# A change to a kernel

A Trainium2 kernel in Tile. Each change is traced through the code before it is run; then its result is given, and at the end why.

## The inputs

From the reference program:

~~~python
kernel_name = 'mk_adaln_d1_jaxref_r4_555c22'
~~~

The reference program's inputs, by name, type and shape:

~~~text
L0_attn_x: float32 [4, 512, 512]
L0_attn_Wq: float32 [512, 2048]
L0_attn_bq: float32 [2048]
L0_attn_Wk: float32 [512, 2048]
L0_attn_bk: float32 [2048]
L0_attn_Wv: float32 [512, 2048]
L0_attn_bv: float32 [2048]
L0_attn_Wo: float32 [2048, 512]
L0_attn_bo: float32 [512]
L0_ffn_gate_weight: float32 [8, 512]
L0_ffn_w_gate: float32 [8, 352, 512]
L0_ffn_w_up: float32 [8, 352, 512]
L0_ffn_w_down: float32 [8, 512, 352]
L0_ffn_sw_gate: float32 [704, 512]
L0_ffn_sw_up: float32 [704, 512]
L0_ffn_sw_down: float32 [512, 704]
L0_c: float32 [4, 512]
L0_wmod: float32 [512, 3072]
~~~

## The kernel

This version passes the check below. Parts that the changes do not touch are left out, as marked.

~~~python
from contextlib import ExitStack
import concourse.bass as bass
import concourse.tile as tile
from concourse import mybir
from concourse._compat import with_exitstack
from concourse.masks import make_causal_mask, make_identity
F32 = mybir.dt.float32
AF = mybir.ActivationFunctionType
ALU = mybir.AluOpType
AX = mybir.AxisListType
PSUM = bass.MemoryType.PSUM
P = 128
B, S, D = 4, 512, 512
H, DH = 16, 128
NE, F, NSH = 8, 352, 2
NC = D // P
NTB = S // P
GH = 2
NG = H // GH
QT = S // H
FCH = [(0, 128), (128, 128), (256, 96)]
FS = NSH * F
SCH = [(i * P, min(P, FS - i * P)) for i in range(-(-FS // P))]
EW = 2 * NC * F + len(FCH) * D
SW = 2 * NC * FS + len(SCH) * D
EGU = 2 * NC * F
TOPK = 2
CAP = B * S
NT = TOPK * B * S // P + NE - 1
NFILL = 5
NROW = NE * CAP + (NE - 1) * P
I32 = mybir.dt.int32
MASKED = -3.0e38
EPS = 1e-5
SA, CA, GA, SB, CB, GB = range(6)
@with_exitstack
def adaln_block_kernel(
    ctx: ExitStack,
    tc: tile.TileContext,
    x: bass.AP,
    wq: bass.AP,
    wk: bass.AP,
    wv: bass.AP,
    wo: bass.AP,
    bq: bass.AP,
    bk: bass.AP,
    bv: bass.AP,
    bo: bass.AP,
    cond: bass.AP,
    wmod: bass.AP,
    router: bass.AP,
    wexp: bass.AP,
    wshr: bass.AP,
    out: bass.AP,
):
    nc = tc.nc
    qscale = DH**-0.5
# ... lines 58 to 63 stand in the diff
    make_identity(nc, ident)
    cmask = const.tile([P, P], F32, name="cmask")
    make_causal_mask(nc, cmask, mask_val=MASKED)
    ones = const.tile([P, P], F32, name="ones")
    nc.gpsimd.memset(ones, 1.0)
    before = const.tile([P, P], F32, name="before")
    nc.gpsimd.affine_select(
        out=before,
        in_=ones,
        compare_op=ALU.is_gt,
        fill=0.0,
        base=0,
        pattern=[[1, P]],
        channel_multiplier=-1,
    )
    rank = const.tile([P, NE], F32, name="rank")
    slot0 = const.tile([P, NE], F32, name="slot0")
    full = const.tile([P, B * NTB], F32, name="full")
    ltri = const.tile([P, NE, NE], F32, name="ltri")
    tileno = const.tile([P, NT], F32, name="tileno")
    nc.gpsimd.memset(ltri, 0.0)
    for e in range(NE):
        nc.gpsimd.memset(rank[:, e : e + 1], float(NE - e))
        nc.gpsimd.memset(slot0[:, e : e + 1], float(CAP * e))
        nc.gpsimd.memset(ltri[:, e, : e + 1], 1.0)
    for k in range(B * NTB):
        nc.gpsimd.memset(full[:, k : k + 1], float(k * P))
    for i in range(NT):
        nc.gpsimd.memset(tileno[:, i : i + 1], float(i))
    nothing = const.tile([P, P], F32, name="nothing")
    nc.gpsimd.memset(nothing, 0.0)
    dram = ctx.enter_context(tc.tile_pool(name="dram", bufs=1, space=bass.MemoryType.DRAM))
    xs = dram.tile([NROW, D], F32, name="xs")
    ys = dram.tile([NT * P, D], F32, name="ys")
    cT = const.tile([P, NC, B], F32, name="cT")
    nc.sync.dma_start(out=cT, in_=cond)
    xres = const.tile([P, B * NTB, D], F32, name="xres")
    hT = const.tile([P, NC, B * S], F32, name="hT")
# ... lines 102 to 110 stand in the diff
    at = const.tile([P, B * NTB, NE], F32, name="at")
    seen = const.tile([P, B * NTB + 1, NE], F32, name="seen")
    nc.gpsimd.memset(seen[:, 0, :], 0.0)
    def load_x(b):
        nc.sync.dma_start(
# ... lines 116 to 174 stand in the diff
            nc.vector.bn_stats(st, xres[:, b * NTB + t, :])
            nc.vector.bn_aggr(mv[:, t, :], st)
        rstd = small.tile([P, NTB], F32, tag="rstd", name=f"rstd_{n}_{b}")
        nc.vector.tensor_scalar_add(rstd, mv[:, :, 1], EPS)
        nc.vector.reciprocal(rstd, rstd)
        nc.scalar.activation(rstd, rstd, AF.Sqrt)
        xh = work.tile([P, NTB, D], F32, tag="xh", bufs=1, name=f"xh_{n}_{b}")
        for t in range(NTB):
            nc.vector.tensor_scalar(
                xh[:, t, :],
                xres[:, b * NTB + t, :],
                mv[:, t, 0:1],
                rstd[:, t : t + 1],
# ... lines 188 to 200 stand in the diff
                nc.tensor.transpose(
                    pt[:, t * P : (t + 1) * P], xh[:, t, c * P : (c + 1) * P], ident
                )
            dst = hT[:, c, b * S : (b + 1) * S]
            if n == 2:
                nc.scalar.copy(dst, pt)
            else:
# ... lines 208 to 219 stand in the diff
        def t8(tag):
            return small.tile([P, NTB, NE], F32, tag=tag, bufs=2, name=f"{tag}_{b}")
        def t1(tag):
            return small.tile([P, NTB], F32, tag=tag, bufs=2, name=f"{tag}_{b}")
        pl = bank("pt", f"prt_{b}")[:, : NTB * NE].rearrange("p (t e) -> p t e", e=NE)
        for t in range(NTB):
            for c in range(NC):
                nc.tensor.matmul(
                    pl[:, t, :],
                    lhsT=hT[:, c, b * S + t * P : b * S + (t + 1) * P],
                    rhs=gwT[:, c, :],
                    start=(c == 0),
                    stop=(c == NC - 1),
                )
        sc, red = t8("sc"), t1("red")
        nc.vector.tensor_copy(sc, pl)
        nc.vector.tensor_reduce(red, sc, AX.X, ALU.max)
        nc.vector.tensor_tensor(sc, sc, bc(red), ALU.subtract)
        nc.scalar.activation(sc, sc, AF.Exp)
        nc.vector.tensor_reduce(red, sc, AX.X, ALU.add)
        nc.vector.reciprocal(red, red)
        nc.vector.tensor_tensor(sc, sc, bc(red), ALU.mult)
        blks = slice(b * NTB, (b + 1) * NTB)
        def top(k):
            best, first = t1(f"m{k}"), t1(f"f{k}")
            hot = hots[k][:, blks, :]
            nc.vector.tensor_reduce(best, sc, AX.X, ALU.max)
            nc.vector.tensor_tensor(hot, sc, bc(best), ALU.is_equal)
            nc.vector.tensor_tensor(
                hot, hot, rank.unsqueeze(1).to_broadcast([P, NTB, NE]), ALU.mult
            )
            nc.vector.tensor_reduce(first, hot, AX.X, ALU.max)
            nc.vector.tensor_tensor(hot, hot, bc(first), ALU.is_equal)
            return best, hot
        m1, hot1 = top(0)
        nc.vector.scalar_tensor_tensor(
# ... lines 256 to 261 stand in the diff
            k = b * NTB + t
            nc.vector.tensor_add(seen[:, k + 1, :], seen[:, k, :], hit[:, t, :])
        pr = bank("pt", f"prk_{b}")[:, : NTB * NE]
        nc.tensor.matmul(
            pr, lhsT=before, rhs=hit.rearrange("p t e -> p (t e)"), start=True, stop=False
        )
        nc.tensor.matmul(
            pr,
            lhsT=ones,
            rhs=seen[:, blks, :].rearrange("p t e -> p (t e)"),
            start=False,
            stop=True,
        )
        nc.vector.tensor_tensor(
            at[:, blks, :],
            pr.rearrange("p (t e) -> p t e", e=NE),
            slot0.unsqueeze(1).to_broadcast([P, NTB, NE]),
            ALU.add,
        )
        for k, hot in ((0, hot1), (1, hot2)):
            mine, slot = t8("mine"), t1("slot")
            nc.vector.tensor_mul(mine, hot, at[:, blks, :])
            nc.vector.tensor_reduce(slot, mine, AX.X, ALU.add)
            nc.vector.tensor_copy(slots[k][:, blks], slot)
            for t in range(NTB):
                sent = nc.gpsimd.indirect_dma_start(
                    out=xs,
                    out_offset=bass.IndirectOffsetOnAxis(
                        ap=slots[k][:, b * NTB + t : b * NTB + t + 1], axis=0
                    ),
                    in_=xh[:, t, :],
                    in_offset=None,
# ... lines 294 to 305 stand in the diff
        def over(a, n):
            return a.unsqueeze(1).to_broadcast([P, n, a.shape[1]])
        def each(a, n):
            return a.unsqueeze(2).to_broadcast([P, a.shape[1], n])
        pn = bank("pt", "pn")[:, :NE]
        nc.tensor.matmul(pn, lhsT=ones, rhs=seen[:, B * NTB, :], start=True, stop=True)
        count = t("count", NE)
        nc.vector.tensor_copy(count, pn)
        begun = t("begun", NE, B * NTB)
        nc.vector.tensor_tensor(
            begun, each(count, B * NTB), over(full, NE), ALU.is_gt
        )
        tiles = t("tiles", NE)
        nc.vector.tensor_reduce(tiles, begun, AX.X, ALU.add)
        upto = t("upto", NE, NE)
        nc.vector.tensor_tensor(upto, ltri, over(tiles, NE), ALU.mult)
        ends = t("ends", NE)
        nc.vector.tensor_reduce(ends, upto, AX.X, ALU.add)
        past = t("past", NT, NE)
        nc.vector.tensor_tensor(past, each(tileno, NE), over(ends, NT), ALU.is_ge)
        which = t("which", NT)
        nc.vector.tensor_reduce(which, past, AX.X, ALU.add)
        nc.vector.tensor_scalar_min(which, which, float(NE - 1))
        expert_of = t("expert_of", NT, dt=I32)
        nc.vector.tensor_copy(expert_of, which)
        step = t("step", NE)
        nc.vector.tensor_scalar(
            step, tiles, float(-P), float(CAP), op0=ALU.mult, op1=ALU.add
        )
        nc.vector.tensor_tensor(past, past, over(step, NT), ALU.mult)
        nc.vector.tensor_reduce(which, past, AX.X, ALU.add)
        nc.vector.scalar_tensor_tensor(
            which, tileno, float(P), which, op0=ALU.mult, op1=ALU.add
        )
        row_of = t("row_of", NT, dt=I32)
        nc.vector.tensor_copy(row_of, which)
        move = t("move", NE)
        nc.vector.tensor_sub(move, ends, tiles)
        nc.vector.scalar_tensor_tensor(
            move, move, float(P), slot0, op0=ALU.mult, op1=ALU.subtract
        )
        nc.vector.tensor_add(at, at, over(move, B * NTB))
        rows = []
        for k in range(TOPK):
            mine, row, found = t("mine", B * NTB, NE), t("row", B * NTB), t(f"rows{k}", B * NTB, dt=I32)
            nc.vector.tensor_mul(mine, hots[k], at)
            nc.vector.tensor_reduce(row, mine, AX.X, ALU.add)
            nc.vector.tensor_copy(found, row)
            rows.append(found)
        return expert_of, row_of, rows
    wqp = right.enter_context(tc.tile_pool(name="wq", bufs=1, side="right"))
    wq_sb = wqp.tile([P, NC, H * DH], F32, name="wq_sb")
    att = left.enter_context(tc.tile_pool(name="att", bufs=2))
    ga_bc = att.tile([P, B, D], F32, tag="ga_bc", bufs=1, name="ga_bc")
    def load_group(g):
        cols = slice(g * GH * DH, (g + 1) * GH * DH)
        wk_g = att.tile([P, NC, GH * DH], F32, tag="wk_g", name=f"wk_{g}")
        wv_g = att.tile([P, NC, GH * DH], F32, tag="wv_g", name=f"wv_{g}")
        wo_g = att.tile([P, GH, D], F32, tag="wo_g", name=f"wo_{g}")
        nc.sync.dma_start(out=wk_g, in_=wk[:, cols].rearrange("(c p) n -> p c n", p=P))
        nc.sync.dma_start(out=wv_g, in_=wv[:, cols].rearrange("(c p) n -> p c n", p=P))
        nc.sync.dma_start(out=wo_g, in_=wo[cols, :].rearrange("(h p) n -> p h n", p=P))
        return wk_g, wv_g, wo_g
    def project_q(g):
        qT = att.tile([P, B, GH * QT, H], F32, tag="qT", bufs=1, name=f"qT_{g}")
        for j in range(H):
            pq = bank("pj", f"pq_{g}_{j}")[:, : B * GH * QT]
            for c in range(NC):
                rows = hT[:, c, :].rearrange("p (b s) -> p b s", b=B)
                nc.tensor.matmul(
                    pq,
                    lhsT=wq_sb[:, c, j * DH : (j + 1) * DH],
                    rhs=rows[:, :, g * GH * QT : (g + 1) * GH * QT],
                    start=(c == 0),
                    stop=(c == NC - 1),
                )
            nc.vector.tensor_scalar(
                qT.rearrange("p b t j -> p (b t) j")[:, :, j],
                pq,
                bqT[:, j : j + 1],
                qscale,
                op0=ALU.add,
                op1=ALU.mult,
            )
        return qT.rearrange("p b t j -> p b (t j)")
    def project_v(g, b, wv_g):
        v = att.tile([P, NTB, GH * DH], F32, tag="v", name=f"v_{g}_{b}")
        for s2 in range(NTB // 2):
            pv = bank("pj", f"pv_{g}_{b}_{s2}")
            for s in range(2):
                for c in range(NC):
                    t0 = b * S + (2 * s2 + s) * P
                    nc.tensor.matmul(
                        pv[:, s * 256 : (s + 1) * 256],
# ... lines 400 to 402 left out
                        stop=(c == NC - 1),
                    )
            nc.scalar.copy(
                v[:, 2 * s2 : 2 * s2 + 2, :].rearrange("p s d -> p (s d)"), pv
            )
        return v
    QO = [i * (i + 1) // 2 * P for i in range(NTB)]
    KO = [0, 512, 896, 1152]
    def scores(g, b, hl, qT, wk_g):
        h = g * GH + hl
        pk = bank("pj", f"pk_{h}_{b}")
        for c in range(NC):
            nc.tensor.matmul(
                pk,
                lhsT=wk_g[:, c, hl * DH : (hl + 1) * DH],
                rhs=hT[:, c, b * S : (b + 1) * S],
                start=(c == 0),
                stop=(c == NC - 1),
            )
        kT = att.tile([P, S], F32, tag="kT", name=f"kT_{h}_{b}")
        nc.scalar.activation(kT, pk, AF.Identity, bias=bkT[:, h : h + 1])
        prob = att.tile([P, 10 * P], F32, tag="prob", name=f"prob_{h}_{b}")
        rsum = small.tile([P, NTB], F32, tag="rsum", name=f"rsum_{h}_{b}")
        for i in range(NTB):
            n = (i + 1) * P
            ps = bank("ps", f"ps_{h}_{b}_{i}")
            q0 = hl * S + i * P
            nc.tensor.matmul(
                ps[:, :n],
                lhsT=qT[:, b, q0 : q0 + P],
                rhs=kT[:, :n],
                start=True,
                stop=True,
            )
            nc.vector.tensor_add(ps[:, n - P : n], ps[:, n - P : n], cmask)
            nmax = small.tile([P, 1], F32, tag="nmax", name=f"nmax_{h}_{b}_{i}")
            nc.vector.tensor_reduce(nmax, ps[:, :n], AX.X, ALU.max, negate=True)
            nc.scalar.activation(
                prob[:, QO[i] : QO[i] + n],
                ps[:, :n],
                AF.Exp,
                bias=nmax,
                accum_out=rsum[:, i : i + 1],
            )
        nc.vector.reciprocal(rsum, rsum)
        for i in range(NTB):
            blk = prob[:, QO[i] : QO[i] + (i + 1) * P]
            nc.vector.tensor_scalar_mul(blk, blk, rsum[:, i : i + 1])
        return prob
    def attend(g, b, hl, prob, v):
        h = g * GH + hl
        probT = att.tile([P, 10 * P], F32, tag="probT", name=f"probT_{h}_{b}")
        for js in ((0,), (1,), (2, 3)):
            pt = bank("pt", f"ppt_{h}_{b}_{js[0]}")
            at = 0
            for j in js:
                for i in range(j, NTB):
                    nc.tensor.transpose(
                        pt[:, at : at + P],
                        prob[:, QO[i] + j * P : QO[i] + (j + 1) * P],
                        ident,
                    )
                    at += P
            dst = probT[:, KO[js[0]] : KO[js[0]] + at]
            if js[0] == 0:
                nc.vector.tensor_copy(dst, pt[:, :at])
            else:
                nc.scalar.copy(dst, pt[:, :at])
        po = bank("po", f"po_{h}_{b}")
        for j in range(NTB):
            nc.tensor.matmul(
                po[:, j * P :],
                lhsT=v[:, j, hl * DH : (hl + 1) * DH],
                rhs=probT[:, KO[j] : KO[j] + (NTB - j) * P],
                start=(j == 0),
                stop=(j == NTB - 1),
            )
        oT = att.tile([P, S], F32, tag="oT", bufs=3, name=f"oT_{h}_{b}")
        nc.scalar.activation(oT, po, AF.Identity, bias=bvT[:, h : h + 1])
        return oT
# ... lines 483 to 498 stand in the diff
            nc.vector.tensor_mul(gy, py, ga_bc[:, b, :])
            xt = xres[:, b * NTB + t, :]
            nc.gpsimd.tensor_add(xt, xt, gy)
# ... lines 502 to 510 stand in the diff
        if hl == GH - 1:
            project_out(g, b, state.pop("oT"), wo_g)
    pending = None
    norm_next = None
    shp = None
    for g in range(NG):
        wk_g, wv_g, wo_g = group
        if g + 1 < NG:
            group = load_group(g + 1)
        if 1 <= g <= NFILL:
            n = NROW // P // NFILL
            nc.sync.dma_start(
                out=xs[(g - 1) * n * P : g * n * P, :].rearrange(
                    "(p n) (c w) -> p (n c) w", p=P, w=P
                ),
                in_=nothing.unsqueeze(1).to_broadcast([P, n * NC, P]),
            )
        qT = project_q(g)
        if g == NG - 1:
            right.close()
            shp = right.enter_context(
                tc.tile_pool(name="shared", bufs=1, side="right")
            )
            ws = shp.tile([P, 2 * NC * FS], F32, name="ws")
            nc.sync.dma_start(out=ws, in_=wshr[:, : 2 * NC * FS])
        for b in range(B):
            v = project_v(g, b, wv_g)
            for hl in range(GH):
                prob = scores(g, b, hl, qT, wk_g)
                if pending is not None:
# ... lines 541 to 558 stand in the diff
        pu = bank("ps", f"pup_{b}_{k}")
        for w, ps in enumerate((pg, pu)):
            for c in range(NC):
                nc.tensor.matmul(
                    ps[:fn, :],
                    lhsT=sgu[:, w, c, f0 : f0 + fn],
                    rhs=hT[:, c, b * S : (b + 1) * S],
# ... lines 566 to 594 stand in the diff
    def other(i):
        if i < 2:
            return {}
        return dict(
            cond=expert[i] != expert[i - 2]
        )
    def load_in(i):
        expert[i] = e = nc.sync.value_load(
            expert_of[0:1, i : i + 1], min_val=0, max_val=NE - 1
        )
        nc.sync.dma_start(
            out=wgu[i % 2],
# ... lines 607 to 612 stand in the diff
        return xt
    def load_down(i):
        e = expert[i]
        nc.sync.dma_start(
            out=wdn[i % 2],
            in_=wexp[bass.ds(e, 1), :, EGU:].rearrange("o p w -> p (o w)"),
            **other(i),
        )
    def tile_in(i, xt):
        pt = bank("pt", f"pxt_{i}")
        for c in range(NC):
            nc.tensor.transpose(
                pt[:, c * P : (c + 1) * P], xt[:, c * P : (c + 1) * P], ident
            )
        xT = moe.tile([P, NC, P], F32, tag="xT", name=f"xT_{i}")
        nc.vector.tensor_copy(xT.rearrange("p c s -> p (c s)"), pt)
        return xT
    def tile_hidden(i, xT):
        pg = bank("pj", f"pgt_{i}")
        pu = bank("ps", f"put_{i}")
        for k, ps in enumerate((pg, pu)):
            for c in range(NC):
                at = (k * NC + c) * F
                nc.tensor.matmul(
                    ps[:, :F],
                    lhsT=xT[:, c, :],
                    rhs=wgu[i % 2][:, at : at + F],
                    start=(c == 0),
                    stop=(c == NC - 1),
                )
        sg = moe.tile([P, F], F32, tag="tsg", name=f"tsg_{i}")
        nc.scalar.activation(sg, pg[:, :F], AF.Silu)
        ht = moe.tile([P, F], F32, tag="ht", name=f"ht_{i}")
        nc.vector.tensor_mul(ht, sg, pu[:, :F])
        return ht
    def tile_turn(i, ht):
        pt = bank("pt", f"pht_{i}")
        for k, (f0, fn) in enumerate(FCH):
            nc.tensor.transpose(pt[:fn, k * P : (k + 1) * P], ht[:, f0 : f0 + fn], ident)
        hT_t = moe.tile([P, len(FCH), P], F32, tag="hTt", name=f"hTt_{i}")
        nc.vector.tensor_copy(
            hT_t[:, 0:2, :].rearrange("p k s -> p (k s)"), pt[:, : 2 * P]
        )
        nc.scalar.copy(hT_t[:96, 2, :], pt[:96, 2 * P : 3 * P])
        return hT_t
    def tile_down(i, hT_t):
        py = bank("po", f"pyt_{i}")
        for k, (_, fn) in enumerate(FCH):
            nc.tensor.matmul(
                py,
                lhsT=hT_t[:fn, k, :],
                rhs=wdn[i % 2][:fn, k * D : (k + 1) * D],
# ... lines 665 to 729 stand in the diff
    import numpy as np
    import concourse.bacc as bacc
    from concourse.bass_utils import run_bass_kernel_spmd
    a = {k.removeprefix("L0_"): np.asarray(v) for k, v in inputs.items()}
    def per_head(v):
        return v.reshape(H, DH).T
    def by_chunk(w):
        e, k, n = w.shape
        c = -(-k // P)
        full = np.zeros((e, c * P, n), w.dtype)
        full[:, :k] = w
        return full.reshape(e, c, P, n).transpose(0, 2, 1, 3).reshape(e, P, c * n)
    def chunked(w):
        return w.T.reshape(NC, P, w.shape[0]).transpose(1, 0, 2)
    given = {
        "x": a["attn_x"],
        "wq": a["attn_Wq"],
        "wk": a["attn_Wk"],
        "wv": a["attn_Wv"],
        "wo": a["attn_Wo"],
        "bq": per_head(a["attn_bq"]),
        "bk": per_head(a["attn_bk"]),
        "bv": per_head(a["attn_bv"]),
        "bo": a["attn_bo"].reshape(1, D),
        "cond": chunked(a["c"]),
        "wmod": a["wmod"],
        "router": chunked(a["ffn_gate_weight"]),
        "wexp": np.concatenate(
            [
                by_chunk(a["ffn_w_gate"].transpose(0, 2, 1)),
                by_chunk(a["ffn_w_up"].transpose(0, 2, 1)),
                by_chunk(a["ffn_w_down"].transpose(0, 2, 1)),
            ],
            axis=2,
        ),
        "wshr": np.concatenate(
            [
                by_chunk(a["ffn_sw_gate"].T[None]),
                by_chunk(a["ffn_sw_up"].T[None]),
                by_chunk(a["ffn_sw_down"].T[None]),
            ],
            axis=2,
        )[0],
    }
    nc = bacc.Bacc("TRN2", target_bir_lowering=False, num_devices=1)
    arrays, args = {}, []
    for name, v in given.items():
        v = np.ascontiguousarray(v)
        arrays[f"in_{name}_dram"] = v
        args.append(
            nc.dram_tensor(
                f"in_{name}_dram", v.shape, mybir.dt.from_np(v.dtype), kind="ExternalInput"
            ).ap()
        )
    args.append(nc.dram_tensor("out_0_dram", (B, S, D), F32, kind="ExternalOutput").ap())
    with tile.TileContext(nc) as tc:
        adaln_block_kernel(tc, *args)
    r = run_bass_kernel_spmd(nc, [arrays], core_ids=[0])
    return r.results[0]["out_0_dram"]
~~~

## The check

Each version is built for the chip and then run in the instruction-level simulator with its race detector on. The run must end, and the outputs must be finite and agree with the reference within bounds. A version can fail by a data race, a semaphore race, a deadlock, NaN or inf, wrong values, a read of memory that it has not written, or a refusal by the build. The simulator fills memory that was never written with NaN and refuses most reads of bytes that still belong to an earlier tile. Tile gives a tile its slot at its first write; tiles of one tag take their slots in the order in which the code first writes them, while other ready work may be reordered; a deadlock over slots is found when the kernel is built.

## Change 1, to the kernel above

~~~diff
--- before.py
+++ after.py
@@ -58,6 +58,7 @@
     const = ctx.enter_context(tc.tile_pool(name="const", bufs=1))
     psum = ctx.enter_context(tc.tile_pool(name="psum", bufs=2, space=PSUM))
     small = ctx.enter_context(tc.tile_pool(name="small", bufs=4))
+    work = ctx.enter_context(tc.tile_pool(name="work", bufs=2))
     def bank(tag, name):
         return psum.tile([P, 512], F32, tag=tag, name=name)
     ident = const.tile([P, P], F32, name="ident")
@@ -102,9 +103,8 @@
     bqT = const.tile([P, H], F32, name="bqT")
     bkT = const.tile([P, H], F32, name="bkT")
     bvT = const.tile([P, H], F32, name="bvT")
-    bo_row = const.tile([1, D], F32, name="bo_row")
     gwT = const.tile([P, NC, NE], F32, name="gwT")
-    mod = const.tile([P, 6, NC, B], F32, name="mod")
+    mod = const.tile([P, 2, NC, B], F32, name="mod")
     hots = [const.tile([P, B * NTB, NE], F32, name=f"hots_{k}") for k in range(TOPK)]
     cw = [const.tile([P, B * NTB], F32, name=f"cw_{k}") for k in range(TOPK)]
     slots = [const.tile([P, B * NTB], I32, name=f"slots_{k}") for k in range(TOPK)]
@@ -116,59 +116,65 @@
             out=xres[:, b * NTB : (b + 1) * NTB, :],
             in_=x[b].rearrange("(t p) d -> p t d", p=P),
         )
-    def gate_rows(dst, sec, b):
-        pg = bank("pj", f"pg_{sec}_{b}")
+    mod_rows = dram.tile([6, B, D], F32, name="mod_rows")
+    cs = small.tile([P, NC, B], F32, tag="cs", bufs=1, name="cs")
+    nc.scalar.activation(cs, cT, AF.Silu)
+    def load_wmod(pool, tag, sec):
+        wm = pool.tile([P, NC, D], F32, tag=tag, bufs=1, name=f"wm_{sec}")
+        nc.sync.dma_start(
+            out=wm,
+            in_=wmod[:, sec * D : (sec + 1) * D].rearrange("(c p) n -> p c n", p=P),
+        )
+        return wm
+    def modulate(sec, wm):
+        pm = bank("pj", f"pm_{sec}")[:B, :]
         for c in range(NC):
-            rep = small.tile([P, P], F32, tag="rep", name=f"rep_{sec}_{b}_{c}")
-            nc.vector.tensor_scalar_mul(rep, ones, mod[:, sec, c, b : b + 1])
             nc.tensor.matmul(
-                pg[:, c * P : (c + 1) * P], lhsT=rep, rhs=ident, start=True, stop=True
-            )
-        nc.scalar.copy(dst, pg)
-    with tc.tile_pool(name="wmod", bufs=2) as wmp:
-        cs = small.tile([P, NC, B], F32, tag="cs", name="cs")
-        nc.scalar.activation(cs, cT, AF.Silu)
-        for n, sec in enumerate((SA, CA, GA, SB, CB, GB)):
-            wm = wmp.tile([P, NC, D], F32, tag="wm", name=f"wm_{sec}")
-            nc.sync.dma_start(
-                out=wm,
-                in_=wmod[:, sec * D : (sec + 1) * D].rearrange("(c p) n -> p c n", p=P),
-            )
-            if n < B:
-                load_x(n)
-            pm = bank("pj", f"pm_{sec}")
-            for m in range(NC):
-                for c in range(NC):
-                    nc.tensor.matmul(
-                        pm[:, m * B : (m + 1) * B],
-                        lhsT=wm[:, c, m * P : (m + 1) * P],
-                        rhs=cs[:, c, :],
-                        start=(c == 0),
-                        stop=(c == NC - 1),
-                    )
-            dst = mod[:, sec].rearrange("p m b -> p (m b)")
-            pv = pm[:, : NC * B]
-            if sec in (CA, CB):
-                nc.vector.tensor_scalar_add(dst, pv, 1.0)
-            elif sec in (SA, SB):
-                nc.vector.tensor_copy(dst, pv)
-            else:
-                g = small.tile([P, NC * B], F32, tag="g", name=f"g_{sec}")
-                nc.vector.tensor_copy(g, pv)
-                sgn = small.tile([P, NC * B], F32, tag="sgn", name=f"sgn_{sec}")
-                nc.vector.tensor_scalar(sgn, g, 0.0, 2.0, op0=ALU.is_ge, op1=ALU.mult)
-                neg = small.tile([P, NC * B], F32, tag="neg", name=f"neg_{sec}")
-                nc.vector.tensor_scalar_mul(neg, g, -1.0)
-                nc.vector.tensor_max(g, g, neg)
-                nc.vector.tensor_scalar_max(g, g, 0.25)
-                nc.vector.tensor_scalar_add(sgn, sgn, -1.0)
-                nc.vector.tensor_mul(dst, sgn, g)
-    for dst, src in ((bqT, bq), (bkT, bk), (bvT, bv), (bo_row, bo), (gwT, router)):
+                pm, lhsT=cs[:, c, :], rhs=wm[:, c, :], start=(c == 0), stop=(c == NC - 1)
+            )
+        row = work.tile([B, D], F32, tag="gy", name=f"row_{sec}")
+        if sec in (CA, CB):
+            nc.vector.tensor_scalar_add(row, pm, 1.0)
+        elif sec in (SA, SB):
+            nc.vector.tensor_copy(row, pm)
+        else:
+            sgn = work.tile([B, D], F32, tag="gy", name=f"sgn_{sec}")
+            nc.vector.tensor_scalar(sgn, pm, 0.0, 2.0, op0=ALU.is_ge, op1=ALU.mult)
+            nc.vector.tensor_scalar_mul(row, pm, -1.0)
+            nc.vector.tensor_max(row, row, pm)
+            nc.vector.tensor_scalar_max(row, row, 0.25)
+            nc.vector.tensor_scalar_add(sgn, sgn, -1.0)
+            nc.vector.tensor_mul(row, row, sgn)
+        if sec in (SA, CA):
+            pt = bank("pt", f"pmt_{sec}")
+            for c in range(NC):
+                nc.tensor.transpose(
+                    pt[:, c * B : (c + 1) * B], row[:, c * P : (c + 1) * P], ident[:B, :B]
+                )
+            nc.vector.tensor_copy(
+                mod[:, sec].rearrange("p c b -> p (c b)"), pt[:, : NC * B]
+            )
+        else:
+            nc.sync.dma_start(out=mod_rows[sec], in_=row)
+    def spread(dst, sec, b=None):
+        if b is None:
+            src = mod_rows[sec].unsqueeze(0).to_broadcast([P, B, D])
+        else:
+            src = mod_rows[sec, b : b + 1, :].to_broadcast([P, D])
+        nc.sync.dma_start(out=dst, in_=src)
+    with tc.tile_pool(name="wmod", bufs=1) as wmp:
+        first = [load_wmod(wmp, "wm0", SA)]
+        load_x(0)
+        first.append(load_wmod(wmp, "wm1", CA))
+        for b in range(1, B):
+            load_x(b)
+        modulate(SA, first[0])
+        modulate(CA, first[1])
+    for dst, src in ((bqT, bq), (bkT, bk), (bvT, bv), (gwT, router)):
         nc.sync.dma_start(out=dst, in_=src)
     right = ExitStack()
     left = ExitStack()
-    work = left.enter_context(tc.tile_pool(name="work", bufs=2))
-    def layer_norm(b, scale_sec, shift_sec, n, shp=None):
+    def normed(b, n):
         mv = small.tile([P, NTB, 2], F32, tag="mv", name=f"mv_{n}_{b}")
         for t in range(NTB):
             st = small.tile([P, 6], F32, tag="st", name=f"st_{n}_{b}_{t}")
@@ -188,13 +194,8 @@
                 op0=ALU.subtract,
                 op1=ALU.mult,
             )
-        if n == 2:
-            rows = shp.tile([P, 2, D], F32, tag="rows", name=f"rows_{b}")
-            gate_rows(rows[:, 0, :], scale_sec, b)
-            gate_rows(rows[:, 1, :], shift_sec, b)
-            for t in range(NTB):
-                nc.vector.tensor_mul(xh[:, t, :], xh[:, t, :], rows[:, 0, :])
-                nc.gpsimd.tensor_add(xh[:, t, :], xh[:, t, :], rows[:, 1, :])
+        return xh
+    def turn(b, n, xh):
         for c in range(NC):
             pt = bank("pt", f"pln_{n}_{b}_{c}")
             for t in range(NTB):
@@ -208,12 +209,18 @@
                 nc.vector.tensor_scalar(
                     dst,
                     pt,
-                    mod[:, scale_sec, c, b : b + 1],
-                    mod[:, shift_sec, c, b : b + 1],
+                    mod[:, CA, c, b : b + 1],
+                    mod[:, SA, c, b : b + 1],
                     op0=ALU.mult,
                     op1=ALU.add,
                 )
-        return xh
+    def by_rows(b, shp, xh):
+        rows = [shp.tile([P, D], F32, tag=f"rows{k}", name=f"rows{k}_{b}") for k in range(2)]
+        spread(rows[0], CB, b)
+        spread(rows[1], SB, b)
+        for t in range(NTB):
+            nc.vector.tensor_mul(xh[:, t, :], xh[:, t, :], rows[0])
+            nc.gpsimd.tensor_add(xh[:, t, :], xh[:, t, :], rows[1])
     def bc(a):
         return a.unsqueeze(2).to_broadcast([P, NTB, NE])
     def route(b, xh):
@@ -256,6 +263,13 @@
             sc, hot1, -2.0, sc, op0=ALU.mult, op1=ALU.add
         )
         m2, hot2 = top(1)
+        den = t1("den")
+        nc.vector.tensor_add(den, m1, m2)
+        nc.vector.tensor_scalar_add(den, den, 1e-20)
+        nc.vector.reciprocal(den, den)
+        nc.vector.tensor_mul(cw[0][:, blks], m1, den)
+        nc.vector.tensor_mul(cw[1][:, blks], m2, den)
+        yield
         hit = t8("hit")
         nc.vector.tensor_add(hit, hot1, hot2)
         for t in range(NTB):
@@ -294,12 +308,7 @@
                 )
                 tc.declare_no_dep(sent.ins, group="sent", reason="no two tokens share a slot")
                 tc.add_to_no_dep_group("sent", sent.ins)
-        den = t1("den")
-        nc.vector.tensor_add(den, m1, m2)
-        nc.vector.tensor_scalar_add(den, den, 1e-20)
-        nc.vector.reciprocal(den, den)
-        nc.vector.tensor_mul(cw[0][:, blks], m1, den)
-        nc.vector.tensor_mul(cw[1][:, blks], m2, den)
+        yield
     def plan_tiles(shp):
         def t(tag, *dims, dt=F32):
             return shp.tile([P, *dims], dt, tag=tag, name=tag)
@@ -483,16 +492,12 @@
     def project_out(g, b, oTs, wo_g):
         for t in range(NTB):
             py = bank("po", f"py_{g}_{b}_{t}")
-            if g == 0:
-                nc.tensor.matmul(
-                    py, lhsT=ones[0:1, :], rhs=bo_row, start=True, stop=False
-                )
             for hl in range(GH):
                 nc.tensor.matmul(
                     py,
                     lhsT=oTs[hl][:, t * P : (t + 1) * P],
                     rhs=wo_g[:, hl, :],
-                    start=(g > 0 and hl == 0),
+                    start=(hl == 0),
                     stop=(hl == GH - 1),
                 )
             gy = work.tile([P, D], F32, tag="gy", name=f"gy_{g}_{b}_{t}")
@@ -502,9 +507,19 @@
     group = load_group(0)
     nc.sync.dma_start(out=wq_sb, in_=wq.rearrange("(c p) n -> p c n", p=P))
     for b in range(B):
-        layer_norm(b, CA, SA, 1)
+        turn(b, 1, normed(b, 1))
+    modulate(GA, load_wmod(work, "xh", GA))
+    spread(ga_bc, GA)
+    bo_bc = work.tile([P, D], F32, tag="gbo", name="bo_bc")
+    nc.sync.dma_start(out=bo_bc, in_=bo.to_broadcast([P, D]))
     for b in range(B):
-        gate_rows(ga_bc[:, b, :], GA, b)
+        gbo = work.tile([P, D], F32, tag="gbo", name=f"gbo_{b}")
+        nc.gpsimd.tensor_mul(gbo, bo_bc, ga_bc[:, b, :])
+        for t in range(NTB):
+            xt = xres[:, b * NTB + t, :]
+            nc.gpsimd.tensor_add(xt, xt, gbo)
+    for sec in (SB, CB, GB):
+        modulate(sec, load_wmod(work, "xh", sec))
     state = {}
     def second_half(g, b, hl, prob, v, wo_g):
         state.setdefault("oT", []).append(attend(g, b, hl, prob, v))
@@ -541,18 +556,17 @@
                     second_half(*pending)
                 pending = (g, b, hl, prob, v, wo_g)
                 if g == NG - 1 and hl == 1 and b > 0:
-                    route(b - 1, layer_norm(b - 1, CB, SB, 2, shp))
+                    xh = normed(b - 1, 2)
+                    by_rows(b - 1, shp, xh)
+                    turn(b - 1, 2, xh)
+                    for _ in route(b - 1, xh):
+                        pass
     second_half(*pending)
-    route(B - 1, layer_norm(B - 1, CB, SB, 2, shp))
-    expert_of, row_of, rows = plan_tiles(shp)
     left.close()
     moe = left.enter_context(tc.tile_pool(name="moe", bufs=2, reuse_waits="tile"))
     gb_bc = moe.tile([P, B, D], F32, tag="gb_bc", bufs=1, name="gb_bc")
-    for b in range(B):
-        gate_rows(gb_bc[:, b, :], GB, b)
     sgu = ws.rearrange("p (w c f) -> p w c f", w=2, c=NC)
     sdn = moe.tile([P, len(SCH), D], F32, tag="sdn", bufs=1, name="sdn")
-    nc.scalar.dma_start(out=sdn.rearrange("p k d -> p (k d)"), in_=wshr[:, 2 * NC * FS :])
     def shared_hidden(b, k):
         f0, fn = SCH[k]
         pg = bank("pj", f"pga_{b}_{k}")
@@ -566,29 +580,28 @@
                     start=(c == 0),
                     stop=(c == NC - 1),
                 )
-        sg = moe.tile([P, S], F32, tag="sg", name=f"sg_{b}_{k}")
+        sg = work.tile([P, S], F32, tag="gbo", name=f"sg_{b}_{k}")
         nc.scalar.activation(sg[:fn, :], pg[:fn, :], AF.Silu)
-        hid = moe.tile([P, S], F32, tag="hid", bufs=3, name=f"hid_{b}_{k}")
+        hid = moe.tile([P, S], F32, tag="hid", bufs=len(SCH) + 1, name=f"hid_{b}_{k}")
         nc.vector.tensor_mul(hid[:fn, :], sg[:fn, :], pu[:fn, :])
         return hid
-    sums = {}
-    def shared_down(b, k, hid):
-        fn = SCH[k][1]
+    def shared_down(b, hids):
         for t in range(NTB):
-            if k == 0:
-                sums[t] = bank("po" if t % 2 else "pt", f"pd_{b}_{t}")
-            nc.tensor.matmul(
-                sums[t],
-                lhsT=hid[:fn, t * P : (t + 1) * P],
-                rhs=sdn[:fn, k, :],
-                start=(k == 0),
-                stop=(k == len(SCH) - 1),
-            )
-            if k == len(SCH) - 1:
-                bt = b * NTB + t
-                sy = moe.tile([P, D], F32, tag="sy", name=f"sy_{bt}")
-                nc.vector.tensor_mul(sy, sums.pop(t), gb_bc[:, b, :])
-                nc.gpsimd.tensor_add(xres[:, bt, :], xres[:, bt, :], sy)
+            pd = bank("po", f"pd_{b}_{t}")
+            for k, (_, fn) in enumerate(SCH):
+                nc.tensor.matmul(
+                    pd,
+                    lhsT=hids[k][:fn, t * P : (t + 1) * P],
+                    rhs=sdn[:fn, k, :],
+                    start=(k == 0),
+                    stop=(k == len(SCH) - 1),
+                )
+            bt = b * NTB + t
+            sy = work.tile([P, D], F32, tag="gy", name=f"sy_{bt}")
+            nc.vector.tensor_mul(sy, pd, gb_bc[:, b, :])
+            nc.gpsimd.tensor_add(xres[:, bt, :], xres[:, bt, :], sy)
+            if b >= half:
+                finish(bt)
     wgu = [moe.tile([P, EGU], F32, tag=f"wgu{j}", bufs=1, name=f"wgu{j}") for j in range(2)]
     wdn = [moe.tile([P, EW - EGU], F32, tag=f"wdn{j}", bufs=1, name=f"wdn{j}") for j in range(2)]
     expert = {}
@@ -607,6 +620,7 @@
             in_=wexp[bass.ds(e, 1), :, :EGU].rearrange("o p w -> p (o w)"),
             **other(i),
         )
+    def load_rows(i):
         r = nc.sync.value_load(row_of[0:1, i : i + 1], min_val=0, max_val=NROW - P)
         xt = moe.tile([P, D], F32, tag="xt", bufs=3, name=f"xt_{i}")
         nc.sync.dma_start(out=xt, in_=xs[bass.ds(r, P), :])
@@ -665,65 +679,101 @@
                 start=(k == 0),
                 stop=(k == len(FCH) - 1),
             )
-        yt = moe.tile([P, D], F32, tag="yt", bufs=3, name=f"yt_{i}")
+        yt = moe.tile([P, D], F32, tag="yt", name=f"yt_{i}")
         nc.scalar.copy(yt, py)
         return yt
     def keep(i, yt):
         nc.sync.dma_start(out=ys[i * P : (i + 1) * P, :], in_=yt)
-    def shared(bs):
-        last = None
-        for b in bs:
-            for k in range(len(SCH)):
-                hid = shared_hidden(b, k)
-                if last is not None:
-                    shared_down(*last)
-                last = (b, k, hid)
-        shared_down(*last)
     half = B // 2
-    shared(range(half))
-    with tc.manual_schedule(engines={mybir.EngineType.SP}):
-        xts = {0: load_in(0)}
+    def finish(bt):
+        b, t = divmod(bt, NTB)
+        nc.sync.dma_start(out=out[b, t * P : (t + 1) * P, :], in_=xres[:, bt, :])
+    y_sb = []
+    def fetch(n, bt):
+        if not y_sb:
+            y_sb.append(work.tile([P, 2, TOPK, D], F32, tag="xh", bufs=1, name="y_sb"))
+        y = y_sb[0][:, n % 2]
+        for k in range(TOPK):
+            nc.gpsimd.indirect_dma_start(
+                out=y[:, k, :],
+                out_offset=None,
+                in_=ys,
+                in_offset=bass.IndirectOffsetOnAxis(ap=rows[k][:, bt : bt + 1], axis=0),
+            )
+    def combine(n, bt):
+        b = bt // NTB
+        y1, y2 = (y_sb[0][:, n % 2, k, :] for k in range(TOPK))
+        nc.vector.tensor_scalar_mul(y1, y1, cw[0][:, bt : bt + 1])
+        nc.vector.scalar_tensor_tensor(
+            y2, y2, cw[1][:, bt : bt + 1], y1, op0=ALU.mult, op1=ALU.add
+        )
+        nc.vector.tensor_mul(y2, y2, gb_bc[:, b, :])
+        nc.gpsimd.tensor_add(xres[:, bt, :], xres[:, bt, :], y2)
+        if b < half:
+            finish(bt)
+    ENG = mybir.EngineType
+    with tc.manual_schedule(engines={ENG.PE, ENG.DVE, ENG.Activation, ENG.SP}):
+        nc.sync.dma_start(
+            out=sdn.rearrange("p k d -> p (k d)"), in_=wshr[:, 2 * NC * FS :]
+        )
+        spread(gb_bc, GB)
+        steps = [(b, k) for b in range(B) for k in range(len(SCH))]
+        first, rest = steps[: len(steps) // 2], steps[len(steps) // 2 :]
+        hids = {b: [] for b in range(B)}
+        def shared(b, k):
+            hids[b].append(shared_hidden(b, k))
+            if k == 0 and b % half > 0:
+                shared_down(b - 1, hids.pop(b - 1))
+        for n, step in enumerate(first):
+            shared(*step)
+            if n == 0:
+                xh = normed(B - 1, 2)
+                by_rows(B - 1, shp, xh)
+            elif n == 2:
+                turn(B - 1, 2, xh)
+            elif n == 3:
+                routing = route(B - 1, xh)
+                next(routing)
+            elif n == 5:
+                next(routing)
+                expert_of, row_of, rows = plan_tiles(shp)
+            elif n == 7:
+                load_in(0)
+                load_in(1)
+                load_down(0)
+                load_down(1)
+            elif n == 10:
+                xts = {0: load_rows(0), 1: load_rows(1)}
+        shared_down(half - 1, hids.pop(half - 1))
         turned = {0: tile_in(0, xts.pop(0))}
-        held, flat, made = {}, {}, {}
-        for i in range(NT + 2):
-            if 1 <= i <= NT:
-                flat[i - 1] = tile_turn(i - 1, held.pop(i - 1))
+        flat, made = {}, {}
+        for i in range(NT + 1):
             if i < NT:
-                load_down(i)
-                if i + 1 < NT:
-                    xts[i + 1] = load_in(i + 1)
-            if i >= 2:
-                keep(i - 2, made.pop(i - 2))
-            if i < NT:
-                held[i] = tile_hidden(i, turned.pop(i))
+                ht = tile_hidden(i, turned.pop(i))
+                if i + 2 < NT:
+                    load_in(i + 2)
+                    xts[i + 2] = load_rows(i + 2)
                 if i + 1 < NT:
                     turned[i + 1] = tile_in(i + 1, xts.pop(i + 1))
-            if 1 <= i <= NT:
-                made[i - 1] = tile_down(i - 1, flat.pop(i - 1))
-    def combine(b):
-        for t in range(NTB):
-            bt = b * NTB + t
-            got = []
-            for k in range(TOPK):
-                y = moe.tile([P, D], F32, tag="y", bufs=4, name=f"y_{bt}_{k}")
-                nc.gpsimd.indirect_dma_start(
-                    out=y,
-                    out_offset=None,
-                    in_=ys,
-                    in_offset=bass.IndirectOffsetOnAxis(ap=rows[k][:, bt : bt + 1], axis=0),
-                )
-                got.append(y)
-            y1, y2 = got
-            nc.vector.tensor_scalar_mul(y1, y1, cw[0][:, bt : bt + 1])
-            nc.vector.scalar_tensor_tensor(
-                y2, y2, cw[1][:, bt : bt + 1], y1, op0=ALU.mult, op1=ALU.add
-            )
-            nc.vector.tensor_mul(y2, y2, gb_bc[:, b, :])
-            nc.vector.tensor_add(y2, y2, xres[:, bt, :])
-            nc.sync.dma_start(out=out[b, t * P : (t + 1) * P, :], in_=y2)
-    shared(range(half, B))
-    for b in range(B):
-        combine(b)
+            if i >= 1:
+                yt = tile_down(i - 1, flat.pop(i - 1))
+                if i + 1 < NT:
+                    load_down(i + 1)
+                keep(i - 1, yt)
+            if i < NT:
+                flat[i] = tile_turn(i, ht)
+        order = [bt for b in (2, 3, 0, 1) for bt in range(b * NTB, (b + 1) * NTB)]
+        for n, step in enumerate(rest):
+            if n == 0:
+                fetch(0, order[0])
+                fetch(1, order[1])
+            elif n <= len(order) // 2:
+                for m in (2 * n - 2, 2 * n - 1):
+                    combine(m, order[m])
+                    if m + 2 < len(order):
+                        fetch(m + 2, order[m + 2])
+            shared(*step)
+        shared_down(B - 1, hids.pop(B - 1))
     left.close()
     right.close()
 def kernel(**inputs):
~~~

### Trace

1. Hunks in order.
 - `work` moves to `ctx`; `bo_row` goes; `mod` shrinks to `[P, 2, NC, B]`.
 - `gate_rows` is replaced by `mod_rows` (DRAM), `load_wmod`, `modulate` (banks `pj`, `pt`; tag `gy`) and `spread`.
 - `layer_norm` splits into `normed`, `turn` and `by_rows` (tags `rows0`, `rows1` in `shp`).
 - `route` becomes a generator with two yields; `den`/`cw` move earlier.
 - `project_out` drops the bias matmul; `gbo` is added to `xres` on GpSimd.
 - `sg`, `sy` and `y_sb` move to `work` (`gbo`, `gy`, `xh`); `hid` gets 7 slots, `yt` 2.
 - `shared_down` takes a whole batch; loads split into `load_in` and `load_rows`; a manual schedule covers PE, DVE, Activation and SP; `fetch` and `finish` are new, and `combine` is rewritten.

2. `modulate`: `lhsT=cs[:, c, :]` is [128,4] and `rhs=wm[:, c, :]` is [128,512], giving [4,512], one 2 KiB bank. The transposes take [4,128] with `ident[:B, :B]` into [128,4]; four fill columns 0..15, and none accumulates. `tensor_max(row, row, pm)` has one PSUM input, as the Trainium skill allows at most one. Only `CA` and `SA` (1, 0) still index `mod`, so size 2 suffices. Gate arithmetic: `sgn` = 2·(g≥0)−1 and `row` = max(|g|, 0.25); the product is the old one.

3. Do readers of `mod_rows` precede writers? `spread(ga_bc, GA)` follows `modulate(GA, ...)`. `SB`, `CB` and `GB` are written before the group loop; `by_rows` and `spread(gb_bc, GB)` come later. The DRAM tile is tracked like `xs` and `ys`. Broadcast sources may repeat in a DMA. Closed.

4. Bias: the residual was ga·(attn+bo); now `gbo = bo_bc * ga_bc[:, b, :]` goes into `xres` after all `normed(b, 1)` calls, so the first norm sees plain x. With `start=(hl == 0)` every `py` group opens its own bank. Values agree.

5. Tag `gbo` has 2 slots, and `bo_bc` stays live through `gbo_3`. Does `gbo_1` demand `bo_bc`'s slot? Slots come from a free pool, so `gbo_1` takes the slot `gbo_0` gives back after its four GpSimd adds. No cycle. Tag `gy` in a gate section holds `sgn` and `row`: two slots, both released before the next section needs them.

6. Tag clash: `by_rows` uses `rows0`/`rows1` in `shp`, and `plan_tiles` uses `t(f"rows{k}", B * NTB, dt=I32)`, the same tags with one buffer. Does a later `rows0_b` take the index tile's slot? The last is `rows0_3`, written at n=0 of the first loop; `plan_tiles` runs at n=5. The index tile is the tag's last tile, written after `rows0_3`'s four multiplies (`rows1_3`: four adds). The slot is sized to the larger tile. It closes by that order.

7. Space, in bytes per partition, 32-byte rounding.
 - const: five [P,P] 2560; rank, slot0, full, ltri, tileno 544; cT 64; xres and hT 65536; biases 192; gwT 128; mod 128; hots 1024; cw 128; slots 128; at 512; seen 544: 71488.
 - small: cs 64; mv, st, rstd, rsum, nmax 640; sc, hit, mine 768; seven `t1` tags 448: 1920.
 - work: xh 8192, gy 4096, gbo 4096: 16384.
 - att: five of 8192, qT 16384, kT 4096, prob and probT 20480, oT 6144: 88064; wq 32768. Attention phase: 210624.
 - moe: gb_bc 8192, sdn 12288, hid 14336, wgu 22528, wdn 12288, xt 6144, xT 4096, tsg 2816, ht 2816, hTt 3072, yt 4096: 92672.
 - shared: ws 22528, rows0/1 4096, other plan tiles 3232: 29856.
 - MoE phase: 71488+1920+16384+92672+29856 = 212320. The Trainium skill's SBUF page gives about 208 KiB usable, about 212,800, leaving about 500. The earlier attention phase summed to 73792+4928+12288+88064+32768 = 211840 and was built, so the peak rises 480. It fits unless the builder reserves more than about 500 bytes; that stays a small risk.

8. Second norm: at g=7, b, hl=1, the pending call just flushed was (7, b, 0), so batch b−1 is projected. For batch 3, `second_half(*pending)` precedes `normed(B - 1, 2)`. `left.close()` drops `att`, but `xh` now lives in `work`, still open.

9. First loop, 12 steps: n=0 runs `normed` and `by_rows`, n=2 `turn`, n=3 the route up to the first yield, n=5 the rest and `plan_tiles`, n=7 `load_in(0)`, n=10 `load_rows`. `expert_of`, `row_of` and `rows` exist before their readers. These steps touch batches 0 and 1 of `hT`, already turned. SP waits at n=7 on DVE work emitted at n=5, and no DVE work before that needs a later SP instruction.

10. `hid`: at (1,0) six tiles of batch 0 plus one are live, seven slots. `shared_down(0)` then frees six. Batch 1 is drained after the loop, before (2,0). `pd` uses 2 `po` banks: t=2 waits for the DVE multiply of t=0, emitted earlier. `sy` waits on GpSimd adds, whose inputs precede it. No cycle.

11. Expert loop.
 - i=0: hidden(0), load_in(2), load_rows(2), tile_in(1), turn(0).
 - i=1: hidden(1), load_in(3), load_rows(3), tile_in(2), down(0), load_down(2), keep(0), turn(1).
 - Middle i=20: load_in(22) overwrites `wgu[0]` after hidden(20) in the code; load_down(21) overwrites `wdn[1]` after down(19).
 - i=38: hidden(38), down(37), keep(37), turn(38); i=39: down(38), keep(38).

 Conditions compare with i−2, the same parity; 0 and 1 load unconditionally, and 2..38 are each covered once. `xt_{i+2}` needs `xt_{i-1}`, consumed by `tile_in(i-1)`. `yt` with 2 slots: copy i waits for keep(i−2), an earlier SP item that waits on nothing later.

12. PSUM in the loop: `pt` alternates pxt_{i+1}, pht_i. DVE order is ht_i, xT_{i+1}, hTt_i, and ACT order is sg_i, yt_{i−1}, the hTt_i copy. PE reaches pht_i only after ht_i's inputs, and each bank's evacuation is earlier in its engine's order. No circular wait.

13. Tail: `fetch` follows all 39 `keep` calls and is tracked through `ys`. `y_sb` takes the single `xh` slot after batch 3's scatters have read `xh`. `fetch(m + 2)` overwrites half m%2 after `combine(m)`, including its GpSimd read of `y2`; the ranges are tracked. Combines run for n=1..8, m=0..15.

14. Does an output leave before both terms? Batches 0 and 1 had `shared_down` earlier, and `combine` finishes them. Batch 2 is combined at n=1,2 and batch 3 at n=3,4; `shared_down(2)` comes at n=6 and `shared_down(3)` at the end, and these finish them. Every block gets both adds and one store.

15. Weighing: no data fault or wait cycle was found. The riskiest new access is the in-place reuse of `y_sb` halves, closed by `fetch(m + 2, ...)` standing after `combine(m, ...)`. The remaining doubt is the margin of about 500 bytes and the large manual order. The forecast is a pass.

Verdict before the run: it passes the check (chance of passing: 75 in 100).

### Result

The version passed the check. It also gave the right result on a Trainium2 chip.

## Why change 1 passed

A near version deadlocked:

~~~text
DeadlockException: Deadlock detected!
Tile pln_2_3_0_7299 (needed by I-7300, InstMatmult from kernel.py::202) is waiting for a slot of tag 'pt' of pool 'psum' (bufs=2); all of that tag's slots are held by pd_0_0_7273, pd_0_2_7277.
If the tiles on a line above must be live at the same time, raise bufs= for their tag or give some of them another tag.
  line 841, in kernel: with tile.TileContext(nc) as tc:
~~~

From that version to this one (the hunks that bear on the fault; 3 others are left out):

~~~diff
--- before.py
+++ after.py
@@ -583,27 +583,24 @@
         sg = work.tile([P, S], F32, tag="gbo", name=f"sg_{b}_{k}")
         nc.scalar.activation(sg[:fn, :], pg[:fn, :], AF.Silu)
-        hid = moe.tile([P, S], F32, tag="hid", bufs=3, name=f"hid_{b}_{k}")
+        hid = moe.tile([P, S], F32, tag="hid", bufs=len(SCH) + 1, name=f"hid_{b}_{k}")
         nc.vector.tensor_mul(hid[:fn, :], sg[:fn, :], pu[:fn, :])
         return hid
-    sums = {}
-    def shared_down(b, k, hid):
-        fn = SCH[k][1]
+    def shared_down(b, hids):
         for t in range(NTB):
-            if k == 0:
-                sums[t] = bank("po" if t % 2 else "pt", f"pd_{b}_{t}")
-            nc.tensor.matmul(
-                sums[t],
-                lhsT=hid[:fn, t * P : (t + 1) * P],
-                rhs=sdn[:fn, k, :],
-                start=(k == 0),
-                stop=(k == len(SCH) - 1),
-            )
-            if k == len(SCH) - 1:
-                bt = b * NTB + t
-                sy = work.tile([P, D], F32, tag="gy", name=f"sy_{bt}")
-                nc.vector.tensor_mul(sy, sums.pop(t), gb_bc[:, b, :])
-                nc.gpsimd.tensor_add(xres[:, bt, :], xres[:, bt, :], sy)
-                if b >= half:
-                    finish(bt)
+            pd = bank("po", f"pd_{b}_{t}")
+            for k, (_, fn) in enumerate(SCH):
+                nc.tensor.matmul(
+                    pd,
+                    lhsT=hids[k][:fn, t * P : (t + 1) * P],
+                    rhs=sdn[:fn, k, :],
+                    start=(k == 0),
+                    stop=(k == len(SCH) - 1),
+                )
+            bt = b * NTB + t
+            sy = work.tile([P, D], F32, tag="gy", name=f"sy_{bt}")
+            nc.vector.tensor_mul(sy, pd, gb_bc[:, b, :])
+            nc.gpsimd.tensor_add(xres[:, bt, :], xres[:, bt, :], sy)
+            if b >= half:
+                finish(bt)
     wgu = [moe.tile([P, EGU], F32, tag=f"wgu{j}", bufs=1, name=f"wgu{j}") for j in range(2)]
     wdn = [moe.tile([P, EW - EGU], F32, tag=f"wdn{j}", bufs=1, name=f"wdn{j}") for j in range(2)]
@@ -723,10 +720,11 @@
         steps = [(b, k) for b in range(B) for k in range(len(SCH))]
         first, rest = steps[: len(steps) // 2], steps[len(steps) // 2 :]
-        last = None
+        hids = {b: [] for b in range(B)}
+        def shared(b, k):
+            hids[b].append(shared_hidden(b, k))
+            if k == 0 and b % half > 0:
+                shared_down(b - 1, hids.pop(b - 1))
         for n, step in enumerate(first):
-            hid = shared_hidden(*step)
-            if last is not None:
-                shared_down(*last)
-            last = (*step, hid)
+            shared(*step)
             if n == 0:
                 xh = normed(B - 1, 2)
@@ -747,5 +745,5 @@
             elif n == 10:
                 xts = {0: load_rows(0), 1: load_rows(1)}
-        shared_down(*last)
+        shared_down(half - 1, hids.pop(half - 1))
         turned = {0: tile_in(0, xts.pop(0))}
         flat, made = {}, {}
~~~

The weakest place is the first manual loop, where PE keeps the written order and other work is woven between shared-expert steps. At n=2, `turn(B - 1, 2, xh)` asks for `pt` banks; at n=3 and n=5 `route` does too.

The near version opened `sums[t]` with `bank("po" if t % 2 else "pt", ...)` at k=0 and freed it only after the k=5 product. `pd_0_0` and `pd_0_2` were first written in the n=1 step, so both `pt` slots were held when n=2 reached the transpose. The message names this: `pln_2_3_0_7299` waits for `pt`, held by `pd_0_0_7273` and `pd_0_2_7277`. Their releases depend on later PE matmuls that the fixed order puts behind the transpose.

The passing code keeps six `hid` tiles in SBUF, `bufs=len(SCH) + 1`, and `shared_down` runs all six matmuls of one t back to back in `bank("po", f"pd_{b}_{t}")`, then the DVE multiply. No accumulator stays open across a woven step, and none is in `pt`. The rule, that a tile waits while all slots of its tag are held, comes from the message. The near version got no program, so nothing of it reached a chip.

The trace in hindsight. The forecast was right. Step 10 decided it: seven `hid` slots cover six tiles of batch 0 plus the first of batch 1, and "`pd` uses 2 `po` banks", with each DVE multiply emitted before the bank is needed again. It did not set `pd` against the `pt` requests of `turn` and `route`, and step 9 traced the same loop without its banks; step 12 checked `pt` only in the expert loop. Step 15 named `y_sb` as riskiest, while the near run failed over `pt`. The sums of step 7 recount to 212320, under about 208 KiB, and the passed build settles that doubt for this builder.

To carry over. When work is woven into a loop under a manual engine order, list which PSUM tiles are still open at each insertion point and compare their tags with the banks the inserted work requests. Closing each accumulation before the next insertion, at the price of more SBUF operand slots, removed the cycle here.
